# Splitting each pair step's one-hot build between the Vector and Scalar engines, with scratch buffers resized to make room

A Trainium2 kernel in raw Bass, reviewed for correctness before it was run.

## The reference

~~~python
import numpy as np
import jax
import jax.numpy as jnp
def _softmax(x, axis=-1):
    return jax.nn.softmax(x, axis=axis)
def _gelu(x):
    return jax.nn.gelu(x, approximate=True)
def _silu(x):
    return jax.nn.silu(x)
def _sigmoid(x):
    return jax.nn.sigmoid(x)
def _layernorm(x, axis=-1, eps=1e-05):
    m = jnp.mean(x, axis=axis, keepdims=True)
    v = jnp.var(x, axis=axis, keepdims=True)
    return (x - m) / jnp.sqrt(v + eps)
def _scatter_add(tgt, idx, src, axis=0):
    return tgt.at[idx].add(src)
def _segment_sum(src, seg, n):
    return jax.ops.segment_sum(src, seg, n)
kernel_name = 'mk_gnn_preln_d1_gnn_r8_b2c915'
def setup_inputs(seed: int=0):
    np.random.seed(seed)
    _w = jnp.asarray
    def _rec_inputs():
        import jax
        import jax.numpy as jnp
        _gk = jax.random.key(seed)
        x = -0.000202 + 1 * jax.random.normal(jax.random.fold_in(_gk, 1), (6250, 128), jnp.float32)
        src = jax.random.randint(jax.random.fold_in(_gk, 2), (100000,), 0, 6250, jnp.int32)
        dst = jax.random.randint(jax.random.fold_in(_gk, 3), (100000,), 0, 6250, jnp.int32)
        _o = jnp.argsort(dst, stable=True)
        src = src[_o]
        dst = dst[_o]
        edge_attr_128 = 9.41057e-06 + 1 * jax.random.normal(jax.random.fold_in(_gk, 11), (100000, 128), jnp.float32)
        return (x, src, dst, edge_attr_128)
    x, src, dst, edge_attr_128 = _rec_inputs()
    def _L0_gnn_setup():
        import jax, jax.numpy as jnp
        import numpy as np
        ALPHA = 0.2
        N_NODES = 6250
        N_EDGES = 200000
        IN_F = 128
        OUT_F = 128
        key = jax.random.key(seed)
        k1, k2, k3, k4, k5 = jax.random.split(key, 5)
        x = jax.random.normal(k1, (N_NODES, IN_F), dtype=jnp.float32)
        edge = jax.random.randint(k2, (2, N_EDGES), 0, N_NODES, dtype=jnp.int64)
        edge_embed = jax.random.normal(k3, (N_EDGES, OUT_F), dtype=jnp.float32)
        a = jax.random.normal(k4, (OUT_F, IN_F + OUT_F), dtype=jnp.float32) * (1.414 * np.sqrt(2.0 / (OUT_F + IN_F + OUT_F)))
        a_2 = jax.random.normal(k5, (1, OUT_F), dtype=jnp.float32) * (1.414 * np.sqrt(2.0 / (1 + OUT_F)))
        return {'x': x, 'edge': edge, 'edge_embed': edge_embed, 'a': a, 'a_2': a_2}
    _L0_gnn_all = _L0_gnn_setup()
    _L0_gnn_in = {k: v for k, v in _L0_gnn_all.items() if k in ('a', 'a_2')}
    del _L0_gnn_all
    return {'x': x, 'src': src, 'dst': dst, 'edge_attr_128': edge_attr_128, 'L0_gnn_a': _L0_gnn_in['a'], 'L0_gnn_a_2': _L0_gnn_in['a_2']}
def reference(x, src, dst, edge_attr_128, L0_gnn_a, L0_gnn_a_2):
    import jax
    import jax.numpy as jnp
    def _L0_gnn_ref(x, edge, edge_embed, a, a_2):
        import jax, jax.numpy as jnp
        import numpy as np
        ALPHA = 0.2
        N_NODES = 6250
        N_EDGES = 200000
        IN_F = 128
        OUT_F = 128
        n_nodes = x.shape[0]
        src = edge[0]
        edge_h = jnp.concatenate([x[src], edge_embed], axis=1)
        edge_m = jnp.einsum('ef,of->eo', edge_h, a)
        powers = -jax.nn.leaky_relu(edge_m @ a_2[0], negative_slope=ALPHA)
        edge_e = jnp.exp(powers)
        e_rowsum = jax.ops.segment_sum(edge_e, src, num_segments=n_nodes)
        e_rowsum = jnp.where(e_rowsum == 0.0, 1e-12, e_rowsum)
        h_prime = jax.ops.segment_sum(edge_e[:, None] * edge_m, src, num_segments=n_nodes)
        return h_prime / e_rowsum[:, None]
    edge_index = jnp.stack([src, dst])
    h = jnp.maximum(_layernorm(x, axis=-1), 0.0)
    x = x + _L0_gnn_ref(h, edge_index, edge_attr_128, L0_gnn_a, L0_gnn_a_2)
    return x
_drawn_inputs = setup_inputs
def setup_inputs(seed=0):
    import zlib
    import numpy as np
    out = dict(_drawn_inputs(seed))
    spreads = {}
    factors = {}
    for name, (base, spread) in spreads.items():
        noise = np.random.default_rng([zlib.crc32(name.encode()), seed]).standard_normal(out[name].shape)
        drawn = base * np.exp(spread * noise) if base else spread * noise
        out[name] = jnp.asarray(drawn.astype(out[name].dtype))
    for name, factor in factors.items():
        out[name] = (out[name] * factor).astype(out[name].dtype)
    return out
~~~

## The kernel before

This version passed the check below.

Parts that the change does not touch are left out, as marked.

~~~python
from contextlib import ExitStack
import numpy as np
import concourse.bass as bass
from concourse import mybir
ALU = mybir.AluOpType
ACT = mybir.ActivationFunctionType
F32 = mybir.dt.float32
BF16 = mybir.dt.bfloat16
I16 = mybir.dt.int16
I32 = mybir.dt.int32
U32 = mybir.dt.uint32
AX_X = mybir.AxisListType.X
ENGINE = mybir.EngineType
P = 128
NODES, EDGES, FEAT = 6250, 100000, 128
EPS = 1e-5
SLOPE = 0.2
TINY = 1e-12
WINDOWS = -(-NODES // P)
BUCKETS = WINDOWS + 1
LAST_ROWS = NODES - (WINDOWS - 1) * P
COLS = EDGES // P
TAIL = EDGES - COLS * P
GT = 8
RG = 7
RT = GT * RG
ROUNDS = -(-(COLS + 1) // RT)
TILES = ROUNDS * RT
GROUPS = ROUNDS * RG
LAST_FULL = COLS - (GROUPS - 1) * GT
CHUNKS = [2, 4, 4, 3, 1]
assert sum(CHUNKS) == ROUNDS and RT >= BUCKETS - 1
FIRST = [sum(CHUNKS[:c]) for c in range(len(CHUNKS))]
STEP_ROUND = [FIRST[c] + c for c in range(len(CHUNKS))]
STEP_ROUNDS = ROUNDS + len(CHUNKS)
STEPS = STEP_ROUNDS * RG
MAXT = max(CHUNKS) * RT
SLOTS = 2 * RG
ROW = FEAT + 4
PROB, PLACE = FEAT, FEAT + 1
SPAN = 9
BB = 5
ADD_LAG = 2
BACKS = RG
PER_BANK = 3
NO_CHECK = "the table's entries are clamped on chip"
FETCH = 5
AHEAD = 3
PLACE_BUFS = 4
BLOCKS = -(-TILES // P)
PLAN = [
    ("stats",), ("count", 0), ("rank", 0), ("nodes",), ("feed", 0, 1), ("feed", 1, 1), ("feed", 2, 4), ("count", 1), ("feed", 6, 4), ("rank", 1),
    ("feed", 10, 11),
    ("pairs", 0, 0, 3, 21, 4), ("count", 2), ("feed", 33, 5), ("rank", 2), ("feed", 38, 13),
    ("pairs", 1, 0, 2, 51, 4), ("count", 3), ("feed", 59, 3), ("rank", 3), ("pairs", 1, 2, 5, 62, 4), ("feed", 74, 5),
    ("pairs", 2, 0, 2, 79, 4), ("count", 4), ("feed", 87, 1), ("rank", 4), ("pairs", 2, 2, 5, 88, 3), ("feed", 97, 1),
    ("pairs", 3, 0, 4, 98, 0), ("pairs", 4, 0, 2, 98, 0),
]
SORTING = ("count", "rank")
def fed_by(entry):
    what, *at = entry
    if what == "feed":
        return at[0], at[1]
    if what == "pairs" and at[4]:
        return at[3], (at[2] - at[1]) * at[4]
    return None
def late_lookups():
    late, sorted_since, last = set(), False, None
    for entry in PLAN:
# ... lines 70 to 72 left out
        if groups:
            if sorted_since and last is not None:
                late.add(groups[0])
            sorted_since, last = False, groups
    return late
LATE = late_lookups()
def stretches(c, r0, r1, g0):
    cuts = {r0, r1} | {r for r in (r1 - 1, CHUNKS[c]) if r0 < r < r1}
    if (c == 0 and r0 == 0) or g0 in LATE:
        cuts.add(r0 + 1)
    cuts = sorted(cuts)
    return list(zip(cuts, cuts[1:]))
def run_feeds(engine, g0, n, feed_group):
    lo, hi = g0 + (g0 in LATE), g0 + n - 1
    if lo > g0 and n > 1:
        feed_group(g0)
    if hi - lo > 1:
# ... lines 90 to 94 left out
def run_pairs(engine, c, r0, r1, g0, per, step, feed_group):
    after = {(j + 1) * RG // per - 1: j for j in range(per)}
    for lo, hi in stretches(c, r0, r1, g0):
# ... lines 98 to 104 left out
        else:
            with engine.Fori(lo, hi) as r:
                body(r)
def hot_buffer(k):
    return 2 if k == RG - 1 else k % 2
def gnn_kernel(nc, x, src, edge_attr, a, a_2, out):
    ctx = ExitStack()
    with ctx:
        def sb(name, shape, dt):
            return ctx.enter_context(nc.sbuf_tensor(name, shape, dt))
        def sem(name):
            return ctx.enter_context(nc.semaphore(name))
        ordered = nc.dram_tensor("ordered_rows", [STEPS * GT * P, ROW], F32, kind="Internal").ap()
        self_part = nc.dram_tensor("self_part", [P, WINDOWS * ROW], F32, kind="Internal").ap()
        places = nc.dram_tensor("places", [TILES, P], BF16, kind="Internal").ap()
        feed = sb("feed", [P, SLOTS * GT * ROW], F32)
        back = sb("back", [P, BACKS * GT * ROW], F32)
        acc = sb("acc", [P, (BUCKETS + SPAN - 1) * ROW], F32)
        table = sb("table", [65, STEPS * GT], I32)
        hots = sb("hots", [P, 3 * GT, P], F32)
        place_rows = sb("place_rows", [P, PLACE_BUFS, GT * P], BF16)
        place_hot = sb("place_hot", [P, GT * P], BF16)
        window_hot = sb("window_hot", [P, GT, BUCKETS], BF16)
        score_parts = sb("score_parts", [P, 3, BUCKETS], BF16)
        score_rest = sb("score_rest", [P, BUCKETS], F32)
        src_row = sb("src_row", [P, TILES], I32)
        place16 = sb("place16", [P, TILES], I16)
        bucket = sb("bucket", [P, TILES], BF16)
        dest = sb("dest", [P, SLOTS * GT], U32)
        junk = sb("junk", [P, GT, P], BF16)
        chosen = sb("chosen", [P, GT, BUCKETS + 1], F32)
        empty = sb("empty", [P, 1, GT * ROW], F32)
        lanes = sb("lanes", [P, P], BF16)
        edge_w = sb("edge_w", [P, FEAT], F32)
        A2T = sb("A2T", [P, FEAT], F32)
        A1w = sb("A1w", [P, FEAT + 1], F32)
        ident = sb("ident", [P, P], F32)
        ident_bf = sb("ident_bf", [P, P], BF16)
        below = sb("below", [P, P], BF16)
        above = sb("above", [P, P], BF16)
        ones_bf = sb("ones_bf", [P, P], BF16)
        zeros = sb("zeros", [1, PER_BANK * (FEAT + 1)], BF16)
        lane = sb("lane", [P, 1], F32)
        bucket_no = sb("bucket_no", [P, BUCKETS], F32)
        bucket_no_bf = sb("bucket_no_bf", [P, BUCKETS], BF16)
        ends = sb("ends", [P, BUCKETS + 1], BF16)
        shift = sb("shift", [P, BUCKETS], F32)
        first_tile = sb("first_tile", [BUCKETS, 1], F32)
        window_tiles_i = sb("window_tiles_i", [P, BUCKETS], I32)
        window_tiles = sb("window_tiles", [P, BUCKETS], F32)
        tiles_to = sb("tiles_to", [P, BUCKETS], F32)
        tiles_before = sb("tiles_before", [P, BUCKETS], F32)
        rows_before = sb("rows_before", [P, BUCKETS + 1], F32)
        zed = sb("zed", [P, GT], F32)
        leaky = sb("leaky", [P, 2, GT], F32)
        moments = sb("moments", [P, WINDOWS, 2], F32)
        eps_col = sb("eps_col", [P, 1], F32)
        rstd = sb("rstd", [P, WINDOWS], F32)
        denom = sb("denom", [P, WINDOWS], F32)
        inv = sb("inv", [P, WINDOWS], F32)
        kept = sb("kept", [P, WINDOWS], F32)
        pair_no = sb("pair_no", [P, MAXT + RT], I16)
        psum_set = sb("psum_set", [65, MAXT + RT + GT], I16)
        hot = sb("hot", [P, BUCKETS * MAXT], BF16)
        count = sb("count", [P, BUCKETS * MAXT], BF16)
        picked = sb("picked", [P, BB * MAXT], F32)
        assert BUCKETS % BB == 0 and RT < MAXT
        rank_i, part_a, part_b, part_c = (picked[:, n * MAXT:(n + 1) * MAXT].bitcast(I32) for n in range(4))
        row_win, row_since, row_wrap = (picked[0:65, n * (MAXT + RT):(n + 1) * (MAXT + RT)] for n in range(3))
        started = count[0:BUCKETS, 0:MAXT + RT]
        a_sb = hots[:, 14:16, :].rearrange("p c f -> p (c f)")
        a2_row = hots[0:1, 16, :]
        ones_row = hots[0:1, 17, :]
        a2_wide = hots[:, 18, :]
        place_bf = hots[:, 0:RG, :].bitcast(BF16).rearrange("p c f -> p (c f)")[:, 0:TILES]
        placeT = hots[:, 20:24, :].bitcast(BF16).rearrange("p c f -> p (c f)")[:, 0:BLOCKS * P]
        stats = feed[:, (SLOTS * GT - 3) * ROW:(SLOTS * GT - 3) * ROW + 6 * WINDOWS]
        psum = ctx.enter_context(nc.psum_tensor("psum", [P, 8 * 512], F32))
        psum_sets = psum[:, 0:6 * 512].rearrange("p (s b f) -> p s b f", s=2, b=3)
        SCORES = 6
        SUMS, SHIFTS, BEFORE, FIRST_TILE = 0, 400, 450, 504
        CONSTS, EDGE_W, NUMBERS, LANES, ZERO = 7, 0, FEAT, 192, 192 + P
        assert FEAT + BUCKETS <= LANES
        assert SUMS + MAXT + RT <= SHIFTS and BEFORE + BUCKETS < FIRST_TILE < 512
        def ranks(c, lo, n, rows=P):
            return bank(7 if c == 0 else SCORES, lo, n, rows)
        def bank(b, lo, n, rows=P):
            return psum[0:rows, b * 512 + lo:b * 512 + lo + n]
        names = """x_loaded a_loaded src_loaded pool_set released landed fed vec hots_done ends_done shift_done picks_done picks_added
            bases_done first_done started_done pairs_done table_done place_made placeT_done placeT_copied place_stored
            weights_step weights_copied consts_done stats_done mean_done var_done std_done rstd_done centred_done
            centredT_done centredT_copied self_done self_copied self_saved parts_done acc_zero
            edge_dots place_hot_done window_hot_done chosen_done zed_done node_scores leaky_done prob_done tagged
            dve_hot step_done rest_zero acc_done inv_done scaled_done scaledT_done scaledT_copied
            out_ready self_added result_done final_loaded stored""".split()
        (x_loaded, a_loaded, src_loaded, pool_set, released, landed, fed, vec, hots_done, ends_done, shift_done, picks_done, picks_added,
         bases_done, first_done, started_done, pairs_done, table_done, place_made, placeT_done, placeT_copied, place_stored,
         weights_step, weights_copied, consts_done, stats_done, mean_done, var_done, std_done, rstd_done, centred_done,
         centredT_done, centredT_copied, self_done, self_copied, self_saved, parts_done, acc_zero,
         edge_dots, place_hot_done, window_hot_done, chosen_done, zed_done, node_scores, leaky_done, prob_done, tagged,
         dve_hot, step_done, rest_zero, acc_done, inv_done, scaled_done, scaledT_done, scaledT_copied,
         out_ready, self_added, result_done, final_loaded, stored) = (sem(n) for n in names)
        load_sem = [sem(f"load{k}") for k in range(RG)]
        place_sem = [sem(f"place{k}") for k in range(RG)]
        filled = [sem(f"filled{c}") for c in range(len(CHUNKS))]
        scattered = [sem(f"scattered{k}") for k in range(RG)]
        back_sem = [sem(f"back{k}") for k in range(RG)]
        feed_g = feed[:, :].rearrange("p (g r) -> p g r", r=GT * ROW)
        back_g = back[:, :].rearrange("p (g r) -> p g r", r=GT * ROW)
        edge_cols = edge_attr[0:COLS * P, :].rearrange("(p t) f -> p t f", t=COLS)
        ordered_g = ordered.rearrange("(g p u) r -> g p (u r)", p=P, u=GT)
        acc_w = acc[:, :].rearrange("p (w r) -> p w r", r=ROW)
        fin_x = feed[:, WINDOWS * ROW:2 * WINDOWS * ROW].rearrange("p (w r) -> p w r", r=ROW)
        stage = hots[:, 0:RG, :]
        stageT = hots[:, RG:2 * RG, :]
        def x_windows(dst):
            whole = x[0:(WINDOWS - 1) * P, :].rearrange("(w p) f -> p w f", p=P)
            return ((dst[:, 0:WINDOWS - 1, 0:FEAT], whole),
                    (dst[0:LAST_ROWS, WINDOWS - 1, 0:FEAT], x[(WINDOWS - 1) * P:NODES, :]))
        PRODUCT, ADD = 32, 64
        LAST_WIN, LAST_OUT = (BUCKETS - 1) * ROW, 5 * 512 + (PER_BANK - 1) * (FEAT + 1)
# ... lines 226 to 230 left out
        def step_no(c, r, k):
            return (STEP_ROUND[c] + r) * RG + k
        def row_tags(slot):
            return feed_g[:, bass.ds(slot, 1), :].rearrange("p g (u r) -> p (g u) r", r=ROW)
        FILL_AHEAD = 7
        for c in range(1, len(CHUNKS)):
            for r in range(FIRST[c], FIRST[c] + CHUNKS[c]):
                assert r >= ROUNDS - 2 or r + FILL_AHEAD >= STEP_ROUND[c] + CHUNKS[c] + 1
        block = ctx.enter_context(nc.Block())
        @block.sync
        def _(sp):
# ... lines 242 to 244 left out
            def load_places(g, k):
                rows = places[bass.ds(g * GT, GT), :].rearrange("(a t) p -> a (t p)", a=1)
                sp.dma_start(place_rows[:, bass.ds(g % PLACE_BUFS, 1), :].rearrange("p a n -> p (a n)"),
                             rows.to_broadcast([P, GT * P])).then_inc(place_sem[k], 16)
            sp.dma_start(src_row[:, 0:COLS], src[0:COLS * P].rearrange("(p t) -> p t", t=COLS)).then_inc(src_loaded, 16)
            sp.wait_ge(pool_set, 1)
            sp.dma_start(src_row[0:TAIL, COLS:COLS + 1],
                         src[COLS * P:EDGES].rearrange("(p t) -> p t", t=1)).then_inc(src_loaded, 16)
            for dst, part in x_windows(acc_w):
                if dst.shape[0] < P:
                    sp.wait_ge(pool_set, 3)
                sp.dma_start(dst, part).then_inc(x_loaded, 16)
            def fill(r, c):
                sp.dma_start(ordered_g[bass.ds(r * RG, RG), :, :].rearrange("g p r -> p g r"),
                             empty[:, :, :].to_broadcast([P, RG, GT * ROW])).then_inc(filled[c], 16)
            fill_chunk = [c for c in range(len(CHUNKS)) for _ in range(CHUNKS[c] + 1)]
            for k in range(2):
# ... lines 262 to 274 left out
            def pass_on(r, k, first, last=False):
# ... lines 276 to 278 left out
                sp.sem_inc(landed, 1)
                if last and k + AHEAD >= RG:
                    return
                if not first or k + AHEAD >= PLACE_BUFS:
                    sp.wait_ge(place_hot_done, g + AHEAD - PLACE_BUFS + 1)
                load_places(g + AHEAD, (k + AHEAD) % RG)
# ... lines 285 to 291 left out
            for k in range(RG):
                pass_on(1, k, False)
                sp.wait_ge(scattered[k], 16 * GT)
                load(2 * RG + k, k, k)
                if k % 2 == 0 and fills < FILL_AHEAD + 2:
                    fill(fills, fill_chunk[fills])
                    fills += 1
            assert fills == FILL_AHEAD + 2 and ROUNDS - 3 + FILL_AHEAD == STEP_ROUNDS - 1
            def later_round(r, c):
                fill(r + FILL_AHEAD, c)
# ... lines 302 to 331 left out
            sp.wait_ge(self_saved, 16)
            sp.wait_ge(back_sem[RG - 1], 16 * STEP_ROUNDS)
            sp.dma_start(feed[:, 0:WINDOWS * ROW], self_part).then_inc(final_loaded, 16)
            for dst, part in x_windows(fin_x):
# ... lines 336 to 344 left out
        def _(pool):
# ... lines 346 to 366 left out
            pool.affine_select(out=below[:, :], in_=below[:, :], compare_op=ALU.is_gt, fill=0.0, base=0,
                               pattern=[[1, P]], channel_multiplier=-1).then_inc(pool_set, 1)
            pool.affine_select(out=above[:, :], in_=above[:, :], compare_op=ALU.is_gt, fill=0.0, base=0,
                               pattern=[[-1, P]], channel_multiplier=1).then_inc(pool_set, 1)
            for m in (ident, ident_bf):
                pool.affine_select(out=m[:, :], in_=m[:, :], compare_op=ALU.not_equal, fill=1.0, base=0,
                                   pattern=[[-1, P]], channel_multiplier=1).then_inc(pool_set, 1)
            pool.iota(pair_no[:, :], [[1, MAXT + RT]], base=0, channel_multiplier=0,
                      allow_small_or_imprecise_dtypes=True).then_inc(pool_set, 1)
            pool.iota(psum_set[:, 0:(MAXT + RT) // (2 * GT) * 2 * GT], [[0, (MAXT + RT) // (2 * GT)], [3 * 512, 2], [0, GT]],
                      base=0, channel_multiplier=0, allow_small_or_imprecise_dtypes=True).then_inc(pool_set, 1)
            pool.iota(psum_set[:, (MAXT + RT) // (2 * GT) * 2 * GT:], [[3 * 512, (GT + (MAXT + RT) % (2 * GT)) // GT], [0, GT]],
                      base=0, channel_multiplier=0, allow_small_or_imprecise_dtypes=True).then_inc(pool_set, 1)
            tags = feed[:, :].rearrange("p (n r) -> p n r", r=ROW)
            pool.memset(tags[:, :, FEAT:ROW], 0.0).then_inc(pool_set, 1)
            pool.iota(lanes[:, :], [[1, P]], base=0, channel_multiplier=0,
                      allow_small_or_imprecise_dtypes=True).then_inc(pool_set, 1)
            def scatter_round(r, parity):
                for k in range(RG):
                    slot = parity * RG + k
                    pool.wait_ge(fed, r * RG + k + 1)
                    if not isinstance(r, int) or r > 0:
                        pool.wait_ge(scattered[k], r * (16 * GT))
                    pool.sem_inc(released, 1)
                    for u in range(GT):
                        n = slot * GT + u
                        pool.indirect_dma_start(
                            out=ordered, out_offset=bass.IndirectOffsetOnAxis(ap=dest[:, n:n + 1], axis=0),
                            in_=feed[:, n * ROW:(n + 1) * ROW], in_offset=None,
                        ).then_inc(scattered[k], 16)
            for c in range(len(CHUNKS)):
                pool.wait_ge(filled[c], 16 * (CHUNKS[c] + 1))
                lo, hi = FIRST[c], FIRST[c] + CHUNKS[c]
                if c == 0 or hi - lo < 3:
                    for r in range(lo, hi):
                        scatter_round(r, r % 2)
# ... lines 403 to 411 left out
        def _(act):
# ... lines 413 to 425 left out
            def constants():
# ... lines 427 to 429 left out
                act.copy(bank(CONSTS, NUMBERS, BUCKETS), bucket_no[:, :]).then_inc(consts_done, 1)
                act.copy(bank(CONSTS, LANES, P), lanes[:, :]).then_inc(consts_done, 1)
                act.copy(bank(CONSTS, ZERO, 1), score_parts[:, 0, 0:1]).then_inc(consts_done, 1)
            def nodes():
                act.wait_ge(var_done, 1)
                act.activation(rstd[:, :], moments[:, :, 1], ACT.Sqrt, bias=eps_col[:, :]).then_inc(std_done, 1)
                act.wait_ge(rstd_done, 1)
                with act.Fori(0, WINDOWS // RG) as i:
                    for k in range(RG):
                        w = RG * i + k
                        act.activation(stage[:, k, :], acc[:, bass.ds(w * ROW, FEAT)], ACT.Relu,
                                       bias=moments[:, bass.ds(w, 1), 0:1].rearrange("p w m -> p (w m)"))\
                           .then_inc(centred_done, 1)
                    for k in range(RG):
                        act.wait_ge(centredT_done, RG * i + k + 1)
                        act.copy(stageT[:, k, :], bank(k, 0, P)).then_inc(centredT_copied, 1)
                    for k in range(RG):
                        w = RG * i + k
                        act.wait_ge(self_done, w + 1)
                        act.activation(acc[:, bass.ds(w * ROW, FEAT + 1)], bank(k, P, FEAT + 1), ACT.Copy,
                                       scale=rstd[:, bass.ds(w, 1)]).then_inc(self_copied, 1)
                act.wait_ge(self_copied, WINDOWS)
                act.dma_start(self_part, acc[:, 0:WINDOWS * ROW]).then_inc(self_saved, 16)
            def scale_rows(g):
                tags = row_tags(g % SLOTS)
                act.wait_ge(leaky_done, g + 1)
                act.activation(tags[:, :, PROB], leaky[:, bass.ds(g % 2, 1), :].rearrange("p a t -> p (a t)"),
                               ACT.Exp, scale=-1.0).then_inc(prob_done, 1)
                act.activation(tags[:, :, PLACE], place16[:, bass.ds(g * GT, GT)], ACT.Copy).then_inc(tagged, 1)
                act.activation(dest[:, bass.ds((g % SLOTS) * GT, GT)], src_row[:, bass.ds(g * GT, GT)], ACT.Copy)
                act.wait_ge(prob_done, g + 1)
                for u in range(GT):
                    emb = tags[:, u, 0:FEAT]
                    last = act.activation(emb, emb, ACT.Copy, scale=tags[:, u, PROB:PROB + 1])
                last.then_inc(fed, 1)
            def feed_group(g):
                if not isinstance(g, int) or (g > 0 and g not in LATE):
                    scale_rows(g - 1)
                if isinstance(g, int) and (g == GROUPS - 1 or g + 1 in LATE):
                    scale_rows(g)
            def read_back(S, k):
                act.dma_start(back_g[:, k:k + 1, :],
                              ordered_g[bass.ds(S, 1), :, :].rearrange("g p r -> p g r")).then_inc(back_sem[k], 16)
            def start_chunk(c):
                if c > 0:
                    act.wait_ge(step_done, STEP_ROUND[c] * RG - RG + FETCH)
                for q in range(RG):
                    act.wait_ge(scattered[q], 16 * GT * (FIRST[c] + CHUNKS[c]))
                for q in range(FETCH):
                    read_back(STEP_ROUND[c] * RG + q, q)
            def step(c, r, k):
                S = step_no(c, r, k)
                if not isinstance(S, int) or S >= 2:
                    act.wait_ge(step_done, S - 1)
                if k + FETCH < RG:
                    read_back(S + FETCH, k + FETCH)
                elif not isinstance(r, int) or r < CHUNKS[c]:
                    read_back(S + FETCH, k + FETCH - RG)
            for what, *at in PLAN:
                if what == "stats":
                    nodes()
                    constants()
                elif what == "feed":
                    run_feeds(act, *at, feed_group)
                elif what == "pairs":
                    if at[1] == 0:
                        start_chunk(at[0])
                    run_pairs(act, *at, step, feed_group)
            act.wait_ge(inv_done, 1)
            with act.Fori(0, WINDOWS // RG) as i:
                for k in range(RG):
                    w = RG * i + k
                    act.activation(stage[:, k, :], acc[:, bass.ds(w * ROW, FEAT)], ACT.Copy,
                                   scale=inv[:, bass.ds(w, 1)]).then_inc(scaled_done, 1)
                for k in range(RG):
                    act.wait_ge(scaledT_done, RG * i + k + 1)
                    act.copy(stageT[:, k, :], bank(k, 0, P)).then_inc(scaledT_copied, 1)
        @block.tensor
        def _(pe):
# ... lines 509 to 533 left out
            def pick_sums(c, i):
                tiles = CHUNKS[c] * RT
                first = isinstance(i, int) and i == 0
                for k in range(BB):
                    pe.wait_ge(picks_done, c * BUCKETS + i * BB + k + 1)
                    pe.matmul(ranks(c, SUMS, tiles), ident[:, :], picked[:, k * tiles:(k + 1) * tiles],
                              start=first and k == 0, stop=k == BB - 1, skip_group_check=True)\
                      .then_inc(picks_added, 1)
            def table_sums(c):
# ... lines 543 to 560 left out
                last.then_inc(node_scores, 1)
            def feed_group(g):
                if not isinstance(g, int) or (g < GROUPS - 1 and g + 1 not in LATE):
                    look_up(g + 1)
            ahead = {}
            def step(c, r, k):
                S = step_no(c, r, k)
                outs = ahead.pop(k) if k > 0 else load_values(ENGINE.PE, S, PRODUCT, GT, LAST_OUT)
                if not isinstance(S, int) or S >= 2:
                    pe.wait_ge(acc_done, S - 1)
                if isinstance(S, int) and S == 0:
                    pe.wait_ge(rest_zero, 1)
                pe.matmul(psum_sets[:, bass.ds(S % 2, 1), 0, 0:PER_BANK * (FEAT + 1)], zeros[:, 0:P], zeros[:, :],
                          start=True, stop=False, skip_group_check=True)
                for u in range(GT):
                    if u == 0:
                        pe.wait_ge(dve_hot, S + 1)
                    if u == GT // 2:
                        if k + 1 < RG:
                            ahead[k + 1] = load_values(ENGINE.PE, step_no(c, r, k + 1), PRODUCT, GT, LAST_OUT)
                    n = (k * GT + u) * ROW
                    last = pe.matmul(psum[:, bass.ds(outs[u], FEAT + 1)], hots[:, hot_buffer(k) * GT + u, :],
                                     back[:, n:n + FEAT + 1], start=False, stop=u == GT - 1,
                                     skip_group_check=True)
                last.then_inc(step_done, 1)
            sorted_c = None
            for what, *at in PLAN:
                groups = fed_by((what, *at))
                if groups and groups[0] in LATE:
                    if sorted_c is not None:
                        pe.wait_ge(table_done, sorted_c + 1)
                    look_up(groups[0])
                if what == "count":
                    rank_sums(at[0])
                elif what == "stats":
                    pe.wait_ge(weights_copied, 4)
                    with pe.Fori(0, 2) as i:
                        products(i)
                elif what == "rank" and at[0] == 0:
                    first_tiles(0)
                    for i in range(BUCKETS // BB):
# ... lines 602 to 619 left out
                elif what == "pairs":
                    if at[1] == 0:
                        pe.wait_ge(table_done, at[0] + 1)
                    run_pairs(pe, *at, step, feed_group)
            pe.wait_ge(acc_done, STEPS)
            def last_products(i):
                for k in range(RG):
                    pe.wait_ge(scaled_done, RG * i + k + 1)
                    if not isinstance(i, int) or i > 0:
                        pe.wait_ge(result_done, RG * (i - 1) + k + 1)
                    pe.transpose(bank(k, 0, P), stage[:, k, :], ident[:, :]).then_inc(scaledT_done, 1)
                for k in range(RG):
                    pe.wait_ge(scaledT_copied, RG * i + k + 1)
                    pe.matmul(bank(k, P, P), stageT[:, k, :], A2T[:, :], start=True, stop=True).then_inc(out_ready, 1)
            last_products(0)
# ... lines 635 to 637 left out
        def _(dve):
# ... lines 639 to 654 left out
            def count_chunk(c):
                t0, tiles = FIRST[c] * RT, CHUNKS[c] * RT
                flat = BUCKETS * tiles
                shape = [P, BUCKETS, tiles]
                numbers, none = bucket_no_bf[:, :], hot[:, 0:flat]
                if c > 0:
                    numbers, none = bank(CONSTS, NUMBERS, BUCKETS), bank(CONSTS, ZERO, 1).to_broadcast([P, flat])
                dve.tensor_tensor(hot[:, 0:flat].rearrange("p (b t) -> p b t", t=tiles),
                                  bucket[:, t0:t0 + tiles].rearrange("p (a t) -> p a t", a=1).to_broadcast(shape),
                                  numbers.rearrange("p (b a) -> p b a", a=1).to_broadcast(shape),
                                  ALU.is_equal).then_inc(hots_done, 1)
                dve.wait_ge(hots_done, c + 1)
# ... lines 667 to 669 left out
            def rank_chunk(c):
# ... lines 671 to 708 left out
                done(dve.tensor_tensor(pa, pa, pc, ALU.bitwise_or))
                done(dve.tensor_scalar(src_row[:, t0:t0 + tiles], pa, float(STEP_ROUND[c] * RT * P), None, ALU.add))
                npairs = tiles + RT
                dve.tensor_scalar(started[:, 0:npairs], pair_no[0:BUCKETS, 0:npairs], first_tile[:, :], None, ALU.is_ge)\
# ... lines 713 to 715 left out
                done(dve.tensor_scalar(win, ranks(c, SUMS, npairs, 65), -1.0, None, ALU.add))
                s0 = STEP_ROUND[c] * RG
                steps = win.rearrange("q (s n) -> q s n", n=GT)
                passed = since.rearrange("q (s n) -> q s n", n=GT)
                adds = table[ADD:ADD + 1, s0 * GT:s0 * GT + npairs].rearrange("q (s n) -> q s n", n=GT)
                row, wide = float(ROW), FEAT + 1
                done(dve.tensor_tensor(passed, steps, steps[:, :, 0:1].to_broadcast([65, npairs // GT, GT]), ALU.subtract))
                dve.tensor_scalar(adds[:, :, 0], steps[ADD:ADD + 1, :, 0], row, None, ALU.mult).then_inc(vec, 1)
                dve.tensor_scalar(adds[:, :, 1], passed[ADD:ADD + 1, :, GT - 1], row, None, ALU.mult).then_inc(vec, 1)
# ... lines 725 to 760 left out
                full, rest = acc_w[:, 0:WINDOWS, FEAT], score_rest[:, 0:WINDOWS]
                done(dve.tensor_copy(score_parts[:, 0, 0:WINDOWS], full))
                done(dve.tensor_tensor(rest, full, score_parts[:, 0, 0:WINDOWS], ALU.subtract))
                done(dve.tensor_copy(score_parts[:, 1, 0:WINDOWS], rest))
                done(dve.tensor_tensor(rest, rest, score_parts[:, 1, 0:WINDOWS], ALU.subtract))
                dve.tensor_copy(score_parts[:, 2, 0:WINDOWS], rest).then_inc(parts_done, 1)
            def start_group(g):
                slot = g % SLOTS
                dve.wait_ge(landed, g + 1)
                dve.tensor_scalar(place_hot[:, :], place_rows[:, bass.ds(g % PLACE_BUFS, 1), :].rearrange("p a n -> p (a n)"),
                                  lane[:, :], None, ALU.is_equal).then_inc(place_hot_done, 1)
                shape = [P, GT, BUCKETS]
                dve.tensor_tensor(window_hot[:, :, :],
                                  bank(CONSTS, NUMBERS, BUCKETS).rearrange("p (a w) -> p a w", a=1).to_broadcast(shape),
                                  bucket[:, bass.ds(g * GT, GT)].rearrange("p (t a) -> p t a", a=1).to_broadcast(shape),
                                  ALU.is_equal).then_inc(window_hot_done, 1)
                for u in range(GT):
                    dve.scalar_tensor_tensor(out=junk[:, u, :],
                                             in0=feed[:, bass.ds((slot * GT + u) * ROW, FEAT)],
                                             scalar=1.0, in1=bank(CONSTS, EDGE_W, FEAT), op0=ALU.mult, op1=ALU.mult,
                                             accum_out=chosen[:, u, BUCKETS:BUCKETS + 1]).then_inc(edge_dots, 1)
            def end_group(g):
                dve.wait_ge(node_scores, g + 1)
                dve.wait_ge(window_hot_done, g + 1)
                dve.tensor_tensor(chosen[:, :, 0:BUCKETS],
                                  bank(SCORES, 0, GT * BUCKETS).rearrange("p (t w) -> p t w", w=BUCKETS),
                                  window_hot[:, :, :], ALU.mult).then_inc(chosen_done, 1)
                dve.wait_ge(chosen_done, g + 1)
                dve.wait_ge(edge_dots, (g + 1) * GT)
                if not isinstance(g, int) or g > 0:
                    dve.wait_ge(leaky_done, g)
                dve.tensor_reduce(zed[:, :], chosen[:, :, :], axis=AX_X, op=ALU.add).then_inc(zed_done, 1)
                dve.wait_ge(zed_done, g + 1)
                if not isinstance(g, int) or g > 1:
                    dve.wait_ge(prob_done, g - 1)
                dve.scalar_tensor_tensor(out=leaky[:, bass.ds(g % 2, 1), :].rearrange("p a t -> p (a t)"),
                                         in0=zed[:, :], scalar=SLOPE, in1=zed[:, :],
                                         op0=ALU.mult, op1=ALU.max).then_inc(leaky_done, 1)
            def feed_group(g):
                end_group(g)
                if not isinstance(g, int) or g < GROUPS - 1:
                    start_group(g + 1)
            def add_step(S, first_win, others):
# ... lines 804 to 807 left out
                def wait():
                    dve.wait_ge(step_done, S + 1)
                    if not isinstance(S, int) or S > 0:
                        dve.wait_ge(acc_done, S)
                with dve.If(others >= PER_BANK * ROW):
                    wait()
                    dve.tensor_tensor(sums[:, 1:], sums[:, 1:], new[:, 1:], ALU.add)
                    dve.drain()
                    dve.tensor_copy(new[:, 1:], bank(CONSTS, ZERO, 1).rearrange("p (b f) -> p b f", b=1)
                                    .to_broadcast([P, 2, PER_BANK * (FEAT + 1)]).rearrange("p b (w f) -> p b w f", w=PER_BANK))
                wait()
                dve.tensor_tensor(sums[:, 0], sums[:, 0], new[:, 0], ALU.add).then_inc(acc_done, 1)
            def step(c, r, k):
                S = step_no(c, r, k)
                lag = not isinstance(S, int) or S >= ADD_LAG
                if isinstance(S, int) and S == 0:
                    dve.wait_ge(self_saved, 16)
                    dve.memset(psum_sets[:, :, 1:, 0:PER_BANK * (FEAT + 1)], 0.0).then_inc(rest_zero, 1)
                    dve.memset(acc[:, :], 0.0).then_inc(acc_zero, 1)
                    dve.wait_ge(acc_zero, 1)
                if lag:
                    first, others = load_values(ENGINE.DVE, S - ADD_LAG, ADD, 2, LAST_WIN)
                    add_step(S - ADD_LAG, first, others)
                dve.wait_ge(back_sem[k], 16 * (STEP_ROUND[c] + r + 1))
                shape, u0 = [P, GT, P], hot_buffer(k) * GT
                tags = back_g[:, k, :].rearrange("p (u r) -> p u r", r=ROW)
                dve.tensor_tensor(hots[:, u0:u0 + GT, :],
                                  bank(CONSTS, LANES, P).rearrange("p (a n) -> p a n", a=1).to_broadcast(shape),
                                  tags[:, :, PLACE:PLACE + 1].to_broadcast(shape),
                                  ALU.is_equal).then_inc(dve_hot, 1)
            for what, *at in PLAN:
                if what == "count":
                    count_chunk(at[0])
                elif what == "rank":
                    rank_chunk(at[0])
                elif what == "stats":
                    node_stats()
                elif what == "nodes":
                    nodes()
                elif what == "feed":
                    run_feeds(dve, *at, feed_group)
                elif what == "pairs":
                    run_pairs(dve, *at, step, feed_group)
            for S in range(STEPS - ADD_LAG, STEPS):
                first, others = load_values(ENGINE.DVE, S, ADD, 2, LAST_WIN)
                add_step(S, first, others)
            dve.wait_ge(acc_done, STEPS)
            total = acc_w[:, 0:WINDOWS, PROB]
            done(dve.tensor_scalar(denom[:, :], total, 0.0, TINY, ALU.is_equal, ALU.mult))
            done(dve.tensor_tensor(denom[:, :], denom[:, :], total, ALU.add))
            dve.reciprocal(inv[:, :], denom[:, :]).then_inc(inv_done, 1)
            dve.wait_ge(inv_done, 1)
            done(dve.tensor_tensor(kept[:, :], total, inv[:, :], ALU.mult))
            dve.wait_ge(final_loaded, 48)
# ... lines 862 to 874 left out
_INS = [("x", F32), ("src", I32), ("edge_attr_128", F32), ("L0_gnn_a", F32), ("L0_gnn_a_2", F32)]
def kernel(x, src, dst, edge_attr_128, L0_gnn_a, L0_gnn_a_2):
# ... lines 877 to 881 left out
    for name, dt in _INS:
        arr = np.ascontiguousarray(given[name])
        arrays[f"in_{name}"] = arr
        args.append(nc.dram_tensor(f"in_{name}", arr.shape, dt, kind="ExternalInput").ap())
    args.append(nc.dram_tensor("out_0", (NODES, FEAT), F32, kind="ExternalOutput").ap())
# ... lines 887 to 890 left out
~~~

## The change

In every pair step the Vector engine compared eight tiles of place tags with the lane numbers to build the eight one-hot matrices that TensorE multiplies. This version leaves the first `DVE_HOTS = 4` to the Vector engine and builds the other four on the Scalar engine as `relu(1 - |place - lane|)`, which is exact for integer tags. TensorE takes the first half once `dve_hot` arrives and the second once `act_hot` arrives, so the two halves overlap. The Vector engine's throw-away output `junk` is cut to four slots, which pays for the Scalar engine's scratch tile `apart`.

~~~diff
--- before.py
+++ after.py
@@ -42,8 +42,9 @@
 BB = 5
 ADD_LAG = 2
 BACKS = RG
 PER_BANK = 3
+DVE_HOTS = 4
 NO_CHECK = "the table's entries are clamped on chip"
 FETCH = 5
 AHEAD = 3
 PLACE_BUFS = 4
@@ -130,9 +131,9 @@
         src_row = sb("src_row", [P, TILES], I32)
         place16 = sb("place16", [P, TILES], I16)
         bucket = sb("bucket", [P, TILES], BF16)
         dest = sb("dest", [P, SLOTS * GT], U32)
-        junk = sb("junk", [P, GT, P], BF16)
+        junk = sb("junk", [P, DVE_HOTS, P], BF16)
         chosen = sb("chosen", [P, GT, BUCKETS + 1], F32)
         empty = sb("empty", [P, 1, GT * ROW], F32)
         lanes = sb("lanes", [P, P], BF16)
         edge_w = sb("edge_w", [P, FEAT], F32)
@@ -158,8 +159,10 @@
         zed = sb("zed", [P, GT], F32)
         leaky = sb("leaky", [P, 2, GT], F32)
         moments = sb("moments", [P, WINDOWS, 2], F32)
         eps_col = sb("eps_col", [P, 1], F32)
+        one_col = sb("one_col", [P, 1], F32)
+        apart = sb("apart", [P, (GT - DVE_HOTS) * P], BF16)
         rstd = sb("rstd", [P, WINDOWS], F32)
         denom = sb("denom", [P, WINDOWS], F32)
         inv = sb("inv", [P, WINDOWS], F32)
         kept = sb("kept", [P, WINDOWS], F32)
@@ -194,16 +197,16 @@
             bases_done first_done started_done pairs_done table_done place_made placeT_done placeT_copied place_stored
             weights_step weights_copied consts_done stats_done mean_done var_done std_done rstd_done centred_done
             centredT_done centredT_copied self_done self_copied self_saved parts_done acc_zero
             edge_dots place_hot_done window_hot_done chosen_done zed_done node_scores leaky_done prob_done tagged
-            dve_hot step_done rest_zero acc_done inv_done scaled_done scaledT_done scaledT_copied
+            dve_hot apart_done act_hot step_done rest_zero acc_done inv_done scaled_done scaledT_done scaledT_copied
             out_ready self_added result_done final_loaded stored""".split()
         (x_loaded, a_loaded, src_loaded, pool_set, released, landed, fed, vec, hots_done, ends_done, shift_done, picks_done, picks_added,
          bases_done, first_done, started_done, pairs_done, table_done, place_made, placeT_done, placeT_copied, place_stored,
          weights_step, weights_copied, consts_done, stats_done, mean_done, var_done, std_done, rstd_done, centred_done,
          centredT_done, centredT_copied, self_done, self_copied, self_saved, parts_done, acc_zero,
          edge_dots, place_hot_done, window_hot_done, chosen_done, zed_done, node_scores, leaky_done, prob_done, tagged,
-         dve_hot, step_done, rest_zero, acc_done, inv_done, scaled_done, scaledT_done, scaledT_copied,
+         dve_hot, apart_done, act_hot, step_done, rest_zero, acc_done, inv_done, scaled_done, scaledT_done, scaledT_copied,
          out_ready, self_added, result_done, final_loaded, stored) = (sem(n) for n in names)
         load_sem = [sem(f"load{k}") for k in range(RG)]
         place_sem = [sem(f"place{k}") for k in range(RG)]
         filled = [sem(f"filled{c}") for c in range(len(CHUNKS))]
@@ -380,8 +383,9 @@
             tags = feed[:, :].rearrange("p (n r) -> p n r", r=ROW)
             pool.memset(tags[:, :, FEAT:ROW], 0.0).then_inc(pool_set, 1)
             pool.iota(lanes[:, :], [[1, P]], base=0, channel_multiplier=0,
                       allow_small_or_imprecise_dtypes=True).then_inc(pool_set, 1)
+            pool.memset(one_col[:, :], 1.0).then_inc(pool_set, 1)
             def scatter_round(r, parity):
                 for k in range(RG):
                     slot = parity * RG + k
                     pool.wait_ge(fed, r * RG + k + 1)
@@ -484,8 +488,23 @@
                 if k + FETCH < RG:
                     read_back(S + FETCH, k + FETCH)
                 elif not isinstance(r, int) or r < CHUNKS[c]:
                     read_back(S + FETCH, k + FETCH - RG)
+                act.wait_ge(back_sem[k], 16 * (STEP_ROUND[c] + r + 1))
+                if isinstance(S, int) and S == 0:
+                    act.wait_ge(pool_set, 27)
+                    act.wait_ge(self_saved, 16)
+                if not isinstance(S, int) or S > 0:
+                    act.wait_ge(act_hot, S)
+                tags = back_g[:, k, :].rearrange("p (u r) -> p u r", r=ROW)
+                for u in range(DVE_HOTS, GT):
+                    v = u - DVE_HOTS
+                    act.activation(apart[:, v * P:(v + 1) * P], lanes[:, :], ACT.Abs, bias=tags[:, u, PLACE:PLACE + 1],
+                                   scale=-1.0).then_inc(apart_done, 1)
+                act.wait_ge(apart_done, (S + 1) * (GT - DVE_HOTS))
+                u0 = hot_buffer(k) * GT
+                act.activation(hots[:, u0 + DVE_HOTS:u0 + GT, :].rearrange("p u n -> p (u n)"), apart[:, :], ACT.Relu,
+                               bias=one_col[:, :], scale=-1.0).then_inc(act_hot, 1)
             for what, *at in PLAN:
                 if what == "stats":
                     nodes()
                     constants()
@@ -574,8 +593,10 @@
                           start=True, stop=False, skip_group_check=True)
                 for u in range(GT):
                     if u == 0:
                         pe.wait_ge(dve_hot, S + 1)
+                    if u == DVE_HOTS:
+                        pe.wait_ge(act_hot, S + 1)
                     if u == GT // 2:
                         if k + 1 < RG:
                             ahead[k + 1] = load_values(ENGINE.PE, step_no(c, r, k + 1), PRODUCT, GT, LAST_OUT)
                     n = (k * GT + u) * ROW
@@ -774,9 +795,9 @@
                                   bank(CONSTS, NUMBERS, BUCKETS).rearrange("p (a w) -> p a w", a=1).to_broadcast(shape),
                                   bucket[:, bass.ds(g * GT, GT)].rearrange("p (t a) -> p t a", a=1).to_broadcast(shape),
                                   ALU.is_equal).then_inc(window_hot_done, 1)
                 for u in range(GT):
-                    dve.scalar_tensor_tensor(out=junk[:, u, :],
+                    dve.scalar_tensor_tensor(out=junk[:, u % DVE_HOTS, :],
                                              in0=feed[:, bass.ds((slot * GT + u) * ROW, FEAT)],
                                              scalar=1.0, in1=bank(CONSTS, EDGE_W, FEAT), op0=ALU.mult, op1=ALU.mult,
                                              accum_out=chosen[:, u, BUCKETS:BUCKETS + 1]).then_inc(edge_dots, 1)
             def end_group(g):
@@ -828,13 +849,13 @@
                 if lag:
                     first, others = load_values(ENGINE.DVE, S - ADD_LAG, ADD, 2, LAST_WIN)
                     add_step(S - ADD_LAG, first, others)
                 dve.wait_ge(back_sem[k], 16 * (STEP_ROUND[c] + r + 1))
-                shape, u0 = [P, GT, P], hot_buffer(k) * GT
+                shape, u0 = [P, DVE_HOTS, P], hot_buffer(k) * GT
                 tags = back_g[:, k, :].rearrange("p (u r) -> p u r", r=ROW)
-                dve.tensor_tensor(hots[:, u0:u0 + GT, :],
+                dve.tensor_tensor(hots[:, u0:u0 + DVE_HOTS, :],
                                   bank(CONSTS, LANES, P).rearrange("p (a n) -> p a n", a=1).to_broadcast(shape),
-                                  tags[:, :, PLACE:PLACE + 1].to_broadcast(shape),
+                                  tags[:, 0:DVE_HOTS, PLACE:PLACE + 1].to_broadcast(shape),
                                   ALU.is_equal).then_inc(dve_hot, 1)
             for what, *at in PLAN:
                 if what == "count":
                     count_chunk(at[0])
~~~

## The check

The check is the build for the chip, then a run in the instruction-level simulator with its race detector on. The run must end, and the outputs must be finite and agree with the reference within bounds. The ways it can end:

A. it passes
B. a data race: two accesses to the same memory (SBUF, PSUM or DRAM) that nothing orders, a PSUM bank conflict among them
C. a semaphore race: a wait that different increments can meet, or an increment or clear that is not ordered with a wait and can change what the wait sees
D. deadlock or hang: instructions wait on each other for ever, whether the build finds the cycle, the simulator stops, or the run times out
E. NaN or inf turns up in an output or on the way
F. wrong values: finite, but they differ from the reference by more than the check allows
G. a read of memory that was never written or still holds another tile's data, or an access out of bounds
H. the build refuses the kernel: no space, an operand or instruction that the hardware rules do not allow, or a check of the builder such as low-precision accumulation
I. the chip stops the program with an error

## The review, before the run

**Numerics.** Tags and lanes are integers up to about 128, so `|place - lane|` is exact in bf16. `Relu` with bias 1 and scale -1 then gives exactly 1 or 0. A finite tag outside the lanes gives 0. Abs and Relu are filler functions in every table set, as the Trainium skill's "ScalarE: Activation LUTs" says.

**`hots` reuse.** `hot_buffer` runs 0,1,0,1,0,1,2 over k, so a buffer returns after two steps at the earliest. ACT waits `step_done >= S-1`, which means PE has finished step S-2. The halves `u0..u0+3` and `u0+4..u0+7` are disjoint. PE waits for `act_hot` at `u == DVE_HOTS`, before its first read of the ACT half. Safe.

**Earlier tenants of the ACT half.**
- Slots 4–7, 12 and 13 held `stage` and `stageT`. ACT itself waited `centredT_done` and `self_done` for their readers.
- Slots 14–15 held `a_sb`, and slots 20–23 held `placeT`. The feed groups order these through `landed`, `node_scores` and `leaky_done` before pairs begin. This assumes SP waits for `place_stored` in lines not shown.
- The final reuse as `stage` follows `act_hot`, PE, `step_done`, `acc_done` and `inv_done`. Safe.

**`back` slots.** Slot k is read after `back_sem[k] >= 16*(STEP_ROUND[c]+r+1)`. Its next load is issued two steps later, after ACT has waited on `apart_done` and `step_done`. Safe.

**`apart`.** Four increments per step meet the wait `(S+1)*4`, ending at 532 after 133 steps. `act.wait_ge(act_hot, S)` keeps the next Abs from overwriting data the Relu still reads. Safe.

**Deadlock.** ACT step S needs PE step S-2 and a load issued five steps earlier or in `start_chunk`. PE step S needs ACT step S. No cycle appears, also with the interleaved feed groups. `pool_set >= 27` needs exactly 26 earlier increments; nine are visible and the rest are in omitted lines. `one_col` is set last, so older waits keep their meaning.

**Space.** `junk` loses 1024 bytes per partition and `apart` takes 1024. `one_col` adds four bytes before padding. The tensors already total about 220,000 bytes, so the balance matters, but the net growth is tiny.

**`junk`: the least trusted place.** `start_group` issues eight `scalar_tensor_tensor` instructions with only `.then_inc(edge_dots, 1)` after each and no wait between them. Before the change each wrote its own `junk[:, u, :]`. The next group came only after `dve.wait_ge(edge_dots, (g + 1) * GT)`.

Now `out=junk[:, u % DVE_HOTS, :]` makes u=4 write the bytes of u=0, u=5 those of u=1, and so on. The first wait on `edge_dots` comes later, in `end_group`. Four pairs of overlapping writes per group have no semaphore or drain between them.

Both writers are on one engine, so the question is whether queue order counts as ordering. The surrounding code says it does not:
- `end_group` waits `leaky_done` only so that `zed` is not overwritten under the same engine's earlier read.
- `add_step` places `dve.drain()` between reading `new[:, 1:]` and overwriting it.
- The new ACT code waits on its own `act_hot` for the same reason.
- Eight discard slots were kept in a nearly full SBUF.

The skill's "VectorE: DVE Perf Modes" also says the pipeline drain between Vector instructions is not a data-visibility fence, though it measured read-after-write rather than write-after-write. The discarded values never reach the output, so the result would be right. A detector that asks for a semaphore between overlapping accesses would still report it at the first feed group. The forecast would be wrong if the detector accepts in-order writes of one engine.

A 0.36, B 0.49, C 0.02, D 0.05, E 0.01, F 0.02, G 0.01, H 0.04, I 0.00

Forecast: B

## The result

The version failed with a data race.

~~~text
RaceCondition: Single-core race (core 0)
WRITE(junk) without proper synchronization with prior op WRITE(junk) which is DVE instruction #145, but this WRITE is only synchronized with DVE instructions through #142.
Prior Instruction I-16499 : DVE TensorScalarPtr out=[dt.bfloat16@junk_set:[[512, 128], [1, 128]], dt.float32@chosen_set+50:[[408, 128], [1, 1]]] in=[dt.float32@feed_set:[[14784, 128], [1, 128]], 1, dt.float32@psum_set+3584:[[4096, 128], [1, 128]]] op0=AluOpType.mult reverse0=False op1=AluOpType.mult reverse1=False apply_transpose=False is_tensor_scalar_addr=False is_scalar_tensor_tensor=True is_tensor_tensor_scan=False negate_second_output=False  update:S[edge_dots]++1
Current Instruction I-16503 : DVE TensorScalarPtr out=[dt.bfloat16@junk_set:[[512, 128], [1, 128]], dt.float32@chosen_set+254:[[408, 128], [1, 1]]] in=[dt.float32@feed_set+528:[[14784, 128], [1, 128]], 1, dt.float32@psum_set+3584:[[4096, 128], [1, 128]]] op0=AluOpType.mult reverse0=False op1=AluOpType.mult reverse1=False apply_transpose=False is_tensor_scalar_addr=False is_scalar_tensor_tensor=True is_tensor_tensor_scan=False negate_second_output=False  update:S[edge_dots]++1
~~~

## The repair

A later version passed the same check. Against the failing version:

~~~diff
--- before.py
+++ after.py
@@ -126,19 +126,19 @@
         place_rows = sb("place_rows", [P, PLACE_BUFS, GT * P], BF16)
         place_hot = sb("place_hot", [P, GT * P], BF16)
         window_hot = sb("window_hot", [P, GT, BUCKETS], BF16)
         score_parts = sb("score_parts", [P, 3, BUCKETS], BF16)
         score_rest = sb("score_rest", [P, BUCKETS], F32)
         src_row = sb("src_row", [P, TILES], I32)
         place16 = sb("place16", [P, TILES], I16)
         bucket = sb("bucket", [P, TILES], BF16)
         dest = sb("dest", [P, SLOTS * GT], U32)
-        junk = sb("junk", [P, DVE_HOTS, P], BF16)
+        junk = sb("junk", [P, GT, P], BF16)
         chosen = sb("chosen", [P, GT, BUCKETS + 1], F32)
         empty = sb("empty", [P, 1, GT * ROW], F32)
         lanes = sb("lanes", [P, P], BF16)
         edge_w = sb("edge_w", [P, FEAT], F32)
         A2T = sb("A2T", [P, FEAT], F32)
         A1w = sb("A1w", [P, FEAT + 1], F32)
         ident = sb("ident", [P, P], F32)
         ident_bf = sb("ident_bf", [P, P], BF16)
         below = sb("below", [P, P], BF16)
@@ -154,19 +154,18 @@
         window_tiles_i = sb("window_tiles_i", [P, BUCKETS], I32)
         window_tiles = sb("window_tiles", [P, BUCKETS], F32)
         tiles_to = sb("tiles_to", [P, BUCKETS], F32)
         tiles_before = sb("tiles_before", [P, BUCKETS], F32)
         rows_before = sb("rows_before", [P, BUCKETS + 1], F32)
         zed = sb("zed", [P, GT], F32)
         leaky = sb("leaky", [P, 2, GT], F32)
         moments = sb("moments", [P, WINDOWS, 2], F32)
         eps_col = sb("eps_col", [P, 1], F32)
-        one_col = sb("one_col", [P, 1], F32)
         apart = sb("apart", [P, (GT - DVE_HOTS) * P], BF16)
         rstd = sb("rstd", [P, WINDOWS], F32)
         denom = sb("denom", [P, WINDOWS], F32)
         inv = sb("inv", [P, WINDOWS], F32)
         kept = sb("kept", [P, WINDOWS], F32)
         pair_no = sb("pair_no", [P, MAXT + RT], I16)
         psum_set = sb("psum_set", [65, MAXT + RT + GT], I16)
         hot = sb("hot", [P, BUCKETS * MAXT], BF16)
         count = sb("count", [P, BUCKETS * MAXT], BF16)
@@ -378,19 +377,18 @@
                       allow_small_or_imprecise_dtypes=True).then_inc(pool_set, 1)
             pool.iota(psum_set[:, 0:(MAXT + RT) // (2 * GT) * 2 * GT], [[0, (MAXT + RT) // (2 * GT)], [3 * 512, 2], [0, GT]],
                       base=0, channel_multiplier=0, allow_small_or_imprecise_dtypes=True).then_inc(pool_set, 1)
             pool.iota(psum_set[:, (MAXT + RT) // (2 * GT) * 2 * GT:], [[3 * 512, (GT + (MAXT + RT) % (2 * GT)) // GT], [0, GT]],
                       base=0, channel_multiplier=0, allow_small_or_imprecise_dtypes=True).then_inc(pool_set, 1)
             tags = feed[:, :].rearrange("p (n r) -> p n r", r=ROW)
             pool.memset(tags[:, :, FEAT:ROW], 0.0).then_inc(pool_set, 1)
             pool.iota(lanes[:, :], [[1, P]], base=0, channel_multiplier=0,
                       allow_small_or_imprecise_dtypes=True).then_inc(pool_set, 1)
-            pool.memset(one_col[:, :], 1.0).then_inc(pool_set, 1)
             def scatter_round(r, parity):
                 for k in range(RG):
                     slot = parity * RG + k
                     pool.wait_ge(fed, r * RG + k + 1)
                     if not isinstance(r, int) or r > 0:
                         pool.wait_ge(scattered[k], r * (16 * GT))
                     pool.sem_inc(released, 1)
                     for u in range(GT):
                         n = slot * GT + u
@@ -485,31 +483,31 @@
                 S = step_no(c, r, k)
                 if not isinstance(S, int) or S >= 2:
                     act.wait_ge(step_done, S - 1)
                 if k + FETCH < RG:
                     read_back(S + FETCH, k + FETCH)
                 elif not isinstance(r, int) or r < CHUNKS[c]:
                     read_back(S + FETCH, k + FETCH - RG)
                 act.wait_ge(back_sem[k], 16 * (STEP_ROUND[c] + r + 1))
                 if isinstance(S, int) and S == 0:
-                    act.wait_ge(pool_set, 27)
+                    act.wait_ge(pool_set, 26)
                     act.wait_ge(self_saved, 16)
                 if not isinstance(S, int) or S > 0:
                     act.wait_ge(act_hot, S)
                 tags = back_g[:, k, :].rearrange("p (u r) -> p u r", r=ROW)
                 for u in range(DVE_HOTS, GT):
                     v = u - DVE_HOTS
                     act.activation(apart[:, v * P:(v + 1) * P], lanes[:, :], ACT.Abs, bias=tags[:, u, PLACE:PLACE + 1],
                                    scale=-1.0).then_inc(apart_done, 1)
                 act.wait_ge(apart_done, (S + 1) * (GT - DVE_HOTS))
                 u0 = hot_buffer(k) * GT
                 act.activation(hots[:, u0 + DVE_HOTS:u0 + GT, :].rearrange("p u n -> p (u n)"), apart[:, :], ACT.Relu,
-                               bias=one_col[:, :], scale=-1.0).then_inc(act_hot, 1)
+                               bias=1.0, scale=-1.0).then_inc(act_hot, 1)
             for what, *at in PLAN:
                 if what == "stats":
                     nodes()
                     constants()
                 elif what == "feed":
                     run_feeds(act, *at, feed_group)
                 elif what == "pairs":
                     if at[1] == 0:
                         start_chunk(at[0])
@@ -790,19 +788,19 @@
                 dve.wait_ge(landed, g + 1)
                 dve.tensor_scalar(place_hot[:, :], place_rows[:, bass.ds(g % PLACE_BUFS, 1), :].rearrange("p a n -> p (a n)"),
                                   lane[:, :], None, ALU.is_equal).then_inc(place_hot_done, 1)
                 shape = [P, GT, BUCKETS]
                 dve.tensor_tensor(window_hot[:, :, :],
                                   bank(CONSTS, NUMBERS, BUCKETS).rearrange("p (a w) -> p a w", a=1).to_broadcast(shape),
                                   bucket[:, bass.ds(g * GT, GT)].rearrange("p (t a) -> p t a", a=1).to_broadcast(shape),
                                   ALU.is_equal).then_inc(window_hot_done, 1)
                 for u in range(GT):
-                    dve.scalar_tensor_tensor(out=junk[:, u % DVE_HOTS, :],
+                    dve.scalar_tensor_tensor(out=junk[:, u, :],
                                              in0=feed[:, bass.ds((slot * GT + u) * ROW, FEAT)],
                                              scalar=1.0, in1=bank(CONSTS, EDGE_W, FEAT), op0=ALU.mult, op1=ALU.mult,
                                              accum_out=chosen[:, u, BUCKETS:BUCKETS + 1]).then_inc(edge_dots, 1)
             def end_group(g):
                 dve.wait_ge(node_scores, g + 1)
                 dve.wait_ge(window_hot_done, g + 1)
                 dve.tensor_tensor(chosen[:, :, 0:BUCKETS],
                                   bank(SCORES, 0, GT * BUCKETS).rearrange("p (t w) -> p t w", w=BUCKETS),
                                   window_hot[:, :, :], ALU.mult).then_inc(chosen_done, 1)
~~~

## Which parts matter

Each of these was run through the same check:

- only the part of the repair at lines 135 to 135 (from `junk = sb("junk", [P, DVE_HOTS, P], BF16)`) of the failing version: was refused by the build ("AssertionError: ran out of SBUF while allocating tensor picked (dt.float32[128, 1120]); need 4480B, have 4448B (base=224896, top=229344) /   line 908, in kernel: gnn_kernel(nc, *args) /   line 173, in gnn_kernel: picked = sb("picked", [P, BB * MAXT], F32)")
- only the part of the repair at lines 799 to 799 (from `dve.scalar_tensor_tensor(out=junk[:, u % DVE_HOTS, :],`) of the failing version: was refused by the build ("IndexError: index 4 for dimension 1 is out of range [0, 4) for [128, 4, 128]. Note bass does not support negative indexing. /   line 658, in gnn_kernel: @block.vector /   line 867, in _: nodes()")
- the repair without its part at lines 135 to 135 (from `junk = sb("junk", [P, DVE_HOTS, P], BF16)`) of the failing version: was refused by the build ("IndexError: index 4 for dimension 1 is out of range [0, 4) for [128, 4, 128]. Note bass does not support negative indexing. /   line 656, in gnn_kernel: @block.vector /   line 865, in _: nodes()")
- the repair without its part at lines 163 to 163 (from `one_col = sb("one_col", [P, 1], F32)`) of the failing version: was refused by the build ("AssertionError: ran out of SBUF while allocating tensor picked (dt.float32[128, 1120]); need 4480B, have 4448B (base=224896, top=229344) /   line 907, in kernel: gnn_kernel(nc, *args) /   line 173, in gnn_kernel: picked = sb("picked", [P, BB * MAXT], F32)")
- the repair without its part at lines 494 to 494 (from `act.wait_ge(pool_set, 27)`) of the failing version: deadlocked ("DeadlockException: Deadlock detected! / simulate(): machine quiescent with 5 timeline(s) still parked — deadlock: /   core 0 I-1587: parked on SemWait { wait: SyncWait { sync_type: semaphore, id: 106, ant_name: Some("fed"), wait_mode: sem_ge_reg, wait_value: None, wait_reg: Some("Pool_tmp_1583") }, receive_overhead_ns: 8 }")
- only the part of the repair at lines 387 to 387 (from `pool.memset(one_col[:, :], 1.0).then_inc(pool_set, 1)`) of the failing version: failed with a data race, as before

## Why

**The fault.** `start_group` issues eight `scalar_tensor_tensor` instructions in a row, each ending in `.then_inc(edge_dots, 1)`, with no wait or drain between them. Each also writes a full-size result that the printed code never reads. Before the change, trip u wrote `junk[:, u, :]`, eight disjoint slots. The change cut the tile to `[P, DVE_HOTS, P]` and the index to `u % DVE_HOTS`. Trips 4 to 7 therefore write the bytes of trips 0 to 3 while nothing has waited for those trips to complete. The first wait on the semaphore is `dve.wait_ge(edge_dots, (g + 1) * GT)`, later, in `end_group`.

**The message, counted out.** One tile of `chosen` spans `BUCKETS + 1 = 51` columns.
- The prior instruction's accumulator goes to `chosen_set+50`, which is u=0. Its input is `feed_set` at offset 0, which is slot 0, u=0.
- The current instruction writes `chosen_set+254`, and 254 = 4·51 + 50, so u=4. Its input offset 528 = 4·132 says the same.
- Both name `junk_set` at offset 0.
- I-16499 and I-16503 lie four apart.

Slot 0 fits the first feed group. The build errors place a failing index under `nodes()` in the Vector block, which suggests that `start_group(0)` is called there. The prior write is DVE #145, and the current one is ordered only through #142. For these two writes on the Vector engine, queue order is not accepted as ordering.

**What cures it.** Two parts act together: `junk` back to `[P, GT, P]`, and `out=junk[:, u, :]`. Either alone is refused by the build. With both, no two of the eight writes overlap. The next group's reuse follows `end_group(g)`, which waits for all `(g + 1) * GT` increments. This removes the overlap; it does not merely hide it.

**What the other parts do.** They make room. With the full `junk` and `one_col` still allocated, the build stops at `picked`: it needs 4480 bytes and has 4448, 32 short. Removing `one_col` frees at least those 32 bytes, although it holds only 4 bytes per partition.
- `bias=1.0` replaces the column.
- Its memset goes.
- The wait falls from 27 to 26, because that memset was the 27th increment.

Taking out only the memset still gave the race, so the memset is no part of the fault, and none of the other lines writes `junk`.

The run that kept `pool_set, 27` deadlocked. In code order, Pool finishes its set-up increments, now 26, and goes on to `scatter_round`. The Scalar engine reaches its first pairs step later in its own stream. There it would wait for a 27th increment that no instruction supplies, and Pool then parks on `fed`, which the Scalar engine raises. Only Pool's wait is printed; the Scalar engine's is inferred from the code.

**Space before the cut.** Restoring `junk` adds 1024 bytes, so the failing version had 992 bytes left after `picked`. The full `junk` with `apart` but without `one_col` fits, as the repair shows. The cut was therefore needed only for the `one_col` allocation.

**Another repair, not run.** Keep four slots and, for `u >= DVE_HOTS`, wait `edge_dots >= g * GT + u - DVE_HOTS + 1` before the write. It needs no extra SBUF but makes the Vector engine wait inside the loop.

**Not settled.** Whether the detector would accept a `dve.drain()` at that place was not run. `bias=1.0` alone on the failing version was not run either.

## On a chip

Probably no harm to the result: in every printed line `junk` is only a discarded output, and the sums that matter go to separate columns of `chosen`. This rests on the code. The Trainium skill's "VectorE: DVE Perf Modes" measures stale same-engine reads after writes, and that page measures no two Vector instructions that write the same bytes.

## The review in hindsight

The forecast was right and named the very pair the tool reported: "u=4 write the bytes of u=0".

The deciding step was to look for the first wait on `edge_dots` and find it only in `end_group`. The review then asked whether queue order on one engine counts as ordering, and answered it from the kernel's own habits: the `leaky_done` wait before `zed` is rewritten, the drain in `add_step`, and the wait on `act_hot`. Its inference that 26 increments precede the `one_col` memset also holds: without that memset the kernel passes when it waits for 26 and deadlocks when it waits for 27.

One point was left loose. The review said the space balance matters and stopped at "the net growth is tiny". It did not ask whether the cut of `junk` was needed. The printed lines could not give the exact headroom, but the runs of parts show that `apart` fits beside the full `junk` and only `one_col` does not.

## What to carry to other kernels

When a scratch or throw-away output of the Vector engine is shrunk, count how many writes to it are issued between two waits on their completion; the buffer needs that many slots, or, before each reuse, a wait on the completion of the earlier write or an explicit drain. Here the checker reported unordered overlapping writes on one engine although no printed line reads the data. When a memset that raises a shared set-up counter is added or removed, recount every wait on that counter: here the stale 27 deadlocked. In a nearly full SBUF a 4-byte column can cost at least 32 bytes per partition, so an immediate bias can decide whether the kernel builds.
